# A change to a kernel

A Trainium2 kernel in Tile for eight cores. Each change is traced through the code before it is run; then its result is given, and at the end why.

## The inputs

From the reference program:

~~~python
kernel_name = 'mk_audio_tower_d1_tok_audfeat768_r4_4eade9'
~~~

The reference program's inputs, by name, type and shape, before any split over the cores:

~~~text
x: bfloat16 [128, 125, 192]
L0_tok_gamma: bfloat16 [192]
L0_tok_beta: bfloat16 [192]
L0_tok_w: bfloat16 [192]
L0_tok_b: bfloat16 [1]
L0_attn_w_qkv: bfloat16 [192, 2304]
L0_attn_w_out: bfloat16 [768, 192]
L0_attn_b_out: bfloat16 [192]
L0_ffn_shared_gate: bfloat16 [192, 384]
L0_ffn_shared_up: bfloat16 [192, 384]
L0_ffn_shared_down: bfloat16 [384, 192]
L0_ffn_routed_gate: bfloat16 [3, 192, 384]
L0_ffn_routed_up: bfloat16 [3, 192, 384]
L0_ffn_routed_down: bfloat16 [3, 384, 192]
L0_ffn_router_w: bfloat16 [192, 3]
L0_ffn_routing_bias: bfloat16 [3]
~~~

## The kernel

This version passes the check below.

~~~python
import numpy as np
import ml_dtypes
from contextlib import ExitStack
import concourse.bass as bass
import concourse.tile as tile
from concourse import mybir
BF = mybir.dt.bfloat16
F32 = mybir.dt.float32
ACT = mybir.ActivationFunctionType
ALU = mybir.AluOpType
AX = mybir.AxisListType
ET = mybir.EngineType
NB, NT, KP, D = 16, 125, 87, 192
H, DH, E, I = 12, 64, 3, 384
HP = H // 2
INNER = H * DH
GB = 4
NG = NB // GB
GT = GB * KP
CH = 116
NCH = GT // CH
EPS = 1e-5
NBLK = HP * GB
UB = 5
NU = (NBLK + UB - 1) // UB
TAB_A = "natural_log_exp_and_others"
TAB_B = "silu_and_others"
def input_shard_spec():
    return {"x": (("core_a", "core_b", "hbm"), None, None)}
def kernel(tc, ins, outs):
    nc = tc.nc
    out = outs[0]
    x = ins["x"]
    ident_np = np.eye(128, dtype=np.float32).astype(ml_dtypes.bfloat16)
    iota_np = np.broadcast_to(np.arange(KP, dtype=np.float32), (128, KP)).astype(ml_dtypes.bfloat16)
    cb_np = np.concatenate([ident_np, iota_np], axis=1)
    tri_np = np.where(np.arange(NT)[None, :] < np.arange(128)[:, None], -1e-30, 0.0).astype(np.float32)
    cb_d = nc.inline_tensor(np.ascontiguousarray(cb_np), name="cbf")
    tri_d = nc.inline_tensor(tri_np, name="ctri")
    with ExitStack() as es:
        cp = es.enter_context(tc.sbuf_pool(name="const", bufs=1))
        wk = es.enter_context(tc.sbuf_pool(name="work", bufs=2))
        pp = es.enter_context(tc.psum_pool(name="ps", bufs=4))
        es.enter_context(tc.manual_schedule(engines={ET.PE, ET.Activation}))
        TT = nc.vector.tensor_tensor
        STT = nc.vector.scalar_tensor_tensor
        TS = nc.vector.tensor_scalar
        MM = nc.tensor.matmul
        def ps(dtype=F32):
            return pp.tile([128, 2, 512 if dtype == F32 else 1024], dtype, name="ps2", tag="ps2")
        dma = nc.sync.dma_start
        cb = cp.tile([128, 128 + KP], BF, name="cb")
        tri = cp.tile([128, NT], F32, name="tri")
        x_sb = cp.tile([128, NB, D], BF, name="x_sb")
        gb = cp.tile([128, 3, D], BF, name="gb")
        b0 = cp.tile([128, 1], BF, name="b0")
        xv = x[:, :, :].rearrange("b n d -> n b d")
        def load_x(g):
            dma(out=x_sb[:NT, g * GB:(g + 1) * GB, :], in_=xv[:, g * GB:(g + 1) * GB, :])
        load_x(0)
        dma(out=gb[:, 0, :], in_=ins["L0_tok_gamma"][:].partition_broadcast(128))
        dma(out=gb[:, 1, :], in_=ins["L0_tok_w"][:].partition_broadcast(128))
        dma(out=cb[:, :], in_=cb_d[:, :])
        dma(out=tri[:, :], in_=tri_d[:, :])
        dma(out=gb[:, 2, :], in_=ins["L0_tok_beta"][:].partition_broadcast(128))
        dma(out=b0[:, :], in_=ins["L0_tok_b"][:].partition_broadcast(128))
        wqkv = cp.tile([128, 2, 3 * INNER], BF, name="wqkv")
        dma(out=wqkv[:, 0, :], in_=ins["L0_attn_w_qkv"][0:128, :])
        dma(out=wqkv[64:128, 1, :], in_=ins["L0_attn_w_qkv"][128:192, :])
        load_x(1)
        load_x(2)
        load_x(3)
        ident = cb[:, 0:128]
        iota = cb[:, 128:128 + KP]
        dma(out=x_sb[NT:NT + 1, :, :], in_=ins["L0_attn_b_out"][:].partition_broadcast(NB).unsqueeze(0))
        wout = cp.tile([128, HP, D], BF, name="wout")
        dma(out=wout[:, :, :], in_=ins["L0_attn_w_out"][:, :].rearrange("(a p) d -> p a d", p=128))
        rw = cp.tile([128, 3, E], BF, name="rw")
        rwd = ins["L0_ffn_router_w"]
        dma(out=rw[:, 0, :], in_=rwd[0:128, :])
        dma(out=rw[0:64, 1, :], in_=rwd[128:192, :])
        dma(out=rw[64:128, 1, :], in_=rwd[0:64, :])
        dma(out=rw[:, 2, :], in_=rwd[64:192, :])
        rb = cp.tile([128, E], BF, name="rb")
        dma(out=rb[:, :], in_=ins["L0_ffn_routing_bias"][:].partition_broadcast(128))
        wgu = cp.tile([128, 2, 2, 4, I], BF, name="wgu")
        for j, nm in enumerate(("gate", "up")):
            s = ins["L0_ffn_shared_" + nm]
            r = ins["L0_ffn_routed_" + nm]
            dma(out=wgu[:, 0, j, 0, :], in_=s[0:128, :])
            dma(out=wgu[0:64, 1, j, 0, :], in_=s[128:192, :])
            dma(out=wgu[:, 0, j, 1:4, :], in_=r[:, 0:128, :].rearrange("e k i -> k e i"))
            dma(out=wgu[0:64, 1, j, 1:4, :], in_=r[:, 128:192, :].rearrange("e k i -> k e i"))
        wd = cp.tile([128, 4, 3, D], BF, name="wd")
        dma(out=wd[:, 0, :, :], in_=ins["L0_ffn_shared_down"][:, :].rearrange("(a p) d -> p a d", p=128))
        dma(out=wd[:, 1:4, :, :].rearrange("p e a d -> p (e a) d"),
            in_=ins["L0_ffn_routed_down"][:, :, :].rearrange("e (a p) d -> p (e a) d", p=128))
        ones = cp.tile([128, 64], BF, name="ones")
        epst = cp.tile([128, 1], F32, name="epst")
        P = cp.tile([128, NB, 2 * CH + KP], BF, name="P")
        nc.gpsimd.memset(P[96:128, 0:GB, CH:CH + KP], 1.0)
        nc.gpsimd.memset(wqkv[0:64, 1, :].bitcast(F32), 0.0)
        nc.gpsimd.memset(ones[:, :], 1.0)
        nc.gpsimd.memset(epst[:, :], EPS)
        nc.gpsimd.memset(P[96:128, GB:, CH:CH + KP], 1.0)
        nc.gpsimd.memset(P[:, :, 0:CH], 0.0)
        nc.gpsimd.memset(P[:, :, CH + KP:], 0.0)
        nc.gpsimd.memset(wgu[64:128, 1, :, :, :].bitcast(F32), 0.0)
        nc.scalar.preload_act_table_set(TAB_A)
        gw = cp.tile([128, D], F32, name="gw")
        junk = cp.tile([128, D], F32, name="junk")
        gsum = cp.tile([128, 1], F32, name="gsum")
        bsum = cp.tile([128, 1], F32, name="bsum")
        csum = cp.tile([128, 1], F32, name="csum")
        STT(out=gw[:], in0=gb[:, 0, :], scalar=1.0, in1=gb[:, 1, :], op0=ALU.mult, op1=ALU.mult, accum_out=gsum[:])
        xn = cp.tile([128, NB, D], BF, name="xn")
        rank = cp.tile([128, NB], F32, name="rank")
        sc = cp.tile([128, NB], F32, name="sc")
        rstd = cp.tile([128, NB], F32, name="rstd")
        nmr = cp.tile([128, NB], F32, name="nmr")
        G = [dict() for _ in range(NG)]
        def moments(t, st, n):
            me, mo, ce, co = st[:n, :, 1], st[:n, :, 4], st[:n, :, 2], st[:n, :, 5]
            TT(out=t[:n, 0], in0=me, in1=mo, op=ALU.add)
            TT(out=t[:n, 1], in0=me, in1=mo, op=ALU.subtract)
            TT(out=t[:n, 2], in0=ce, in1=co, op=ALU.add)
            TT(out=t[:n, 1], in0=t[:n, 1], in1=t[:n, 1], op=ALU.mult)
            STT(out=t[:n, 3], in0=t[:n, 1], scalar=D / 4.0, in1=t[:n, 2], op0=ALU.mult, op1=ALU.add)
        def sel_a(g):
            bs = range(g * GB, (g + 1) * GB)
            gs = slice(g * GB, (g + 1) * GB)
            n = NT
            dot = wk.tile([128, GB], F32, name="dot")
            st = wk.tile([128, GB, 6], F32, name="st")
            for i, b in enumerate(bs):
                nc.vector.bn_stats(out=st[:n, i, :], in_=x_sb[:n, b, :])
            t = wk.tile([128, 10, GB], F32, name="tsm")
            moments(t, st, n)
            TS(out=t[:n, 4], in0=t[:n, 3], scalar1=1.0 / D, scalar2=EPS, op0=ALU.mult, op1=ALU.add)
            nc.scalar.activation(out=t[:n, 5], in_=t[:n, 4], func=ACT.Ln)
            nc.scalar.activation(out=t[:n, 6], in_=t[:n, 5], func=ACT.Exp, scale=-0.5)
            for i, b in enumerate(bs):
                STT(out=junk[:n], in0=x_sb[:n, b, :], scalar=1.0, in1=gw[:n], op0=ALU.mult, op1=ALU.mult,
                    accum_out=dot[:n, i:i + 1])
            if g == 0:
                STT(out=junk[:], in0=gb[:, 2, :], scalar=1.0, in1=gb[:, 1, :], op0=ALU.mult, op1=ALU.mult,
                    accum_out=bsum[:])
                TT(out=csum[:], in0=bsum[:], in1=b0[:], op=ALU.add)
            TT(out=t[:n, 7], in0=t[:n, 6], in1=t[:n, 6], op=ALU.mult)
            TT(out=t[:n, 7], in0=t[:n, 7], in1=t[:n, 4], op=ALU.mult)
            TS(out=t[:n, 7], in0=t[:n, 7], scalar1=-0.5, scalar2=1.5, op0=ALU.mult, op1=ALU.add)
            TT(out=rstd[:n, gs], in0=t[:n, 6], in1=t[:n, 7], op=ALU.mult)
            STT(out=nmr[:n, gs], in0=t[:n, 0], scalar=-0.5, in1=rstd[:n, gs], op0=ALU.mult, op1=ALU.mult)
            TT(out=t[:n, 8], in0=dot[:n, :], in1=rstd[:n, gs], op=ALU.mult)
            STT(out=t[:n, 9], in0=nmr[:n, gs], scalar=gsum[:n, 0:1], in1=t[:n, 8], op0=ALU.mult, op1=ALU.add)
            TS(out=sc[:n, gs], in0=t[:n, 9], scalar1=csum[:n, 0:1], scalar2=None, op0=ALU.add)
            s3 = wk.tile([128, 3, GB], BF, name="s3")
            nc.vector.tensor_copy(out=s3[:n, 0], in_=sc[:n, gs])
            TT(out=t[:n, 0], in0=sc[:n, gs], in1=s3[:n, 0], op=ALU.subtract)
            nc.vector.tensor_copy(out=s3[:n, 1], in_=t[:n, 0])
            TT(out=s3[:n, 2], in0=t[:n, 0], in1=s3[:n, 1], op=ALU.subtract)
            G[g]["s3"] = s3
            if g > 0:
                for i, b in enumerate(bs):
                    nc.gpsimd.tensor_scalar(out=xn[:n, b, :], in0=x_sb[:n, b, :], scalar1=rstd[:n, b:b + 1],
                                            scalar2=nmr[:n, b:b + 1], op0=ALU.mult, op1=ALU.add)
        def sel_b(g):
            bs = range(g * GB, (g + 1) * GB)
            n = NT
            s3 = G[g]["s3"]
            srow = ps()
            for i, b in enumerate(bs):
                for k in range(3):
                    MM(srow[:n, 0, i * n:(i + 1) * n], lhsT=s3[:n, k, i:i + 1].to_broadcast([n, n]),
                       rhs=ident[:n, :n], start=(k == 0), stop=(k == 2))
            if g == 0:
                for i, b in enumerate(bs):
                    nc.scalar.activation(out=xn[:n, b, :], in_=x_sb[:n, b, :], func=ACT.Identity,
                                         scale=rstd[:n, b:b + 1], bias=nmr[:n, b:b + 1])
            jk = wk.tile([128, NT], BF, name="jk")
            for i, b in enumerate(bs):
                STT(out=jk[:n], in0=srow[:n, 0, i * n:(i + 1) * n], scalar=sc[:n, b:b + 1], in1=tri[:n],
                    op0=ALU.subtract, op1=ALU.is_gt, accum_out=rank[:n, b:b + 1])
                TS(out=P[:n, b, CH:CH + KP], in0=iota[:n], scalar1=rank[:n, b:b + 1], scalar2=None, op0=ALU.is_equal)
        def sel_c(g):
            n = NT
            gx = ps()
            for i in range(GB):
                b = g * GB + i
                sl = slice(i * KP, (i + 1) * KP)
                MM(gx[:, 0, sl], lhsT=xn[:n, b, 0:128], rhs=P[:n, b, CH:CH + KP], start=True, stop=True)
                MM(gx[:, 1, sl], lhsT=xn[:n, b, 64:192], rhs=P[:n, b, CH:CH + KP], start=True, stop=True)
            G[g]["xnT"] = xnT = wk.tile([128, 2, GT], BF, name="xnT")
            nc.scalar.copy(out=xnT[:], in_=gx[:, :, 0:GT])
        def alloc_qkv(g):
            G[g]["qT"] = wk.tile([128, HP, GT], BF, name="qT")
            G[g]["kT"] = wk.tile([128, HP, GT], BF, name="kT")
            G[g]["V"] = wk.tile([128, GB, INNER], BF, name="V")
            G[g]["oT"] = wk.tile([128, HP, GT], BF, name="oT")
        def qk_unit(g, p):
            xnT = G[g]["xnT"]
            t = ps()
            for j in range(2):
                e0 = j * INNER + p * 128
                for k in range(2):
                    MM(t[:, j, 0:GT], lhsT=wqkv[:, k, e0:e0 + 128], rhs=xnT[:, k, :], start=(k == 0), stop=(k == 1))
            nc.scalar.copy(out=G[g]["qT"][:, p, :], in_=t[:, 0, 0:GT])
            nc.vector.tensor_copy(out=G[g]["kT"][:, p, :], in_=t[:, 1, 0:GT])
        def v_unit(g, b):
            xnT = G[g]["xnT"]
            bs = slice(b * KP, (b + 1) * KP)
            t = ps()
            for j in range(2):
                e0 = 2 * INNER + j * 384
                for k in range(2):
                    MM(t[:KP, j, 0:384], lhsT=xnT[:, k, bs], rhs=wqkv[:, k, e0:e0 + 384], start=(k == 0), stop=(k == 1))
            nc.scalar.copy(out=G[g]["V"][:KP, b, :].rearrange("p (a e) -> p a e", a=2), in_=t[:KP, :, 0:384])
        def qkv_units(g):
            alloc_qkv(g)
            return [lambda p=p: qk_unit(g, p) for p in range(HP)] + [lambda b=b: v_unit(g, b) for b in range(GB)]
        def at_r(g, u):
            qT, kT = G[g]["qT"], G[g]["kT"]
            blks = range(u * UB, min((u + 1) * UB, NBLK))
            nb = len(blks)
            T = ps()
            for i, blk in enumerate(blks):
                p, b = divmod(blk, GB)
                bs = slice(b * KP, (b + 1) * KP)
                for par in range(2):
                    r = slice(par * 64, par * 64 + 64)
                    MM(T[:KP, par, i * KP:(i + 1) * KP], lhsT=kT[r, p, bs], rhs=qT[r, p, bs], start=True, stop=True)
            at = wk.tile([128, 2, UB * KP], BF, name="at", bufs=3)
            nc.scalar.activation(out=at[:KP, :, 0:nb * KP], in_=T[:KP, :, 0:nb * KP], func=ACT.Exp, scale=DH ** -0.5)
            G[g]["at", u] = at
        def at_c(g, u):
            V, oT, at = G[g]["V"], G[g]["oT"], G[g]["at", u]
            blks = range(u * UB, min((u + 1) * UB, NBLK))
            w = len(blks) * KP
            O = ps()
            for i, blk in enumerate(blks):
                p, b = divmod(blk, GB)
                for par in range(2):
                    h = 2 * p + par
                    MM(O[par * 64:par * 64 + 64, 0, i * KP:(i + 1) * KP], lhsT=V[:KP, b, h * 64:(h + 1) * 64],
                       rhs=at[:KP, par, i * KP:(i + 1) * KP], start=True, stop=True)
            for par in range(2):
                MM(O[par * 64:par * 64 + 64, 1, 0:w], lhsT=ones[:KP, :], rhs=at[:KP, par, 0:w], start=True, stop=True)
            lz = wk.tile([128, UB * KP], F32, name="lz")
            rz = wk.tile([128, UB * KP], F32, name="rz")
            nc.scalar.activation(out=lz[:, 0:w], in_=O[:, 1, 0:w], func=ACT.Ln)
            nc.scalar.activation(out=rz[:, 0:w], in_=lz[:, 0:w], func=ACT.Exp, scale=-1.0)
            o0 = u * UB * KP
            TT(out=oT[:].rearrange("p a n -> p (a n)")[:, o0:o0 + w], in0=O[:, 0, 0:w], in1=rz[:, 0:w], op=ALU.mult)
        def attn_units(g):
            units = [lambda: (at_r(g, 0), at_r(g, 1))]
            for u in range(NU):
                def f(u=u):
                    at_c(g, u)
                    if u + 2 < NU:
                        at_r(g, u + 2)
                units.append(f)
            return units
        def wout_units(g):
            hp = ps()
            h = wk.tile([128, NCH, D], F32, name="h")
            st = wk.tile([128, NCH, 6], F32, name="st2")
            G[g]["h"], G[g]["st2"] = h, st
            n = CH
            def unit(c):
                hs = hp[:n, c // 2, (c % 2) * D:(c % 2 + 1) * D]
                t0 = g * GT + c * CH
                bl = list(range(t0 // KP, (t0 + CH - 1) // KP + 1))
                for i, b in enumerate(bl):
                    o = CH + t0 - b * KP
                    MM(hs, lhsT=P[:NT + 1, b, o:o + CH], rhs=x_sb[:NT + 1, b, :], start=(i == 0), stop=False)
                for p in range(HP):
                    MM(hs, lhsT=G[g]["oT"][:, p, c * CH:(c + 1) * CH], rhs=wout[:, p, :], start=False, stop=(p == HP - 1))
                nc.scalar.copy(out=h[:n, c, :], in_=hs)
                nc.vector.bn_stats(out=st[:n, c, :], in_=hs)
            return [lambda c=c: unit(c) for c in range(NCH)]
        def ln2(g):
            n = CH
            h, st = G[g]["h"], G[g]["st2"]
            t = wk.tile([128, 8, NCH], F32, name="tsm2")
            moments(t, st, n)
            nc.scalar.activation(out=t[:n, 4], in_=t[:n, 3], func=ACT.Ln, scale=1.0 / D, bias=epst[:n, 0:1])
            nc.scalar.activation(out=t[:n, 5], in_=t[:n, 4], func=ACT.Exp, scale=-0.5)
            STT(out=t[:n, 6], in0=t[:n, 0], scalar=-0.5, in1=t[:n, 5], op0=ALU.mult, op1=ALU.mult)
            hf = wk.tile([128, NCH, D], F32, name="hf", bufs=1)
            hn = wk.tile([128, NCH, 2 * D], BF, name="hn", bufs=1)
            G[g]["hn"] = hn
            for c in range(NCH):
                TS(out=hf[:n, c, :], in0=h[:n, c, :], scalar1=t[:n, 5, c:c + 1], scalar2=t[:n, 6, c:c + 1],
                   op0=ALU.mult, op1=ALU.add)
            nc.scalar.copy(out=hn[:n, :, 0:D], in_=hf[:n])
            TT(out=hn[:n, :, D:], in0=hf[:n], in1=hn[:n, :, 0:D], op=ALU.subtract)
        def tr(g):
            n = CH
            hn = G[g]["hn"]
            tp = ps(BF)
            for k in range(3):
                for c in range(NCH):
                    o = (k % 2) * GT + c * CH
                    nc.tensor.transpose(tp[:, k // 2, o:o + CH], in_=hn[:n, c, k * 128:(k + 1) * 128],
                                        identity=ident[:n, :n])
            G[g]["hnT"] = hnT = wk.tile([128, 3, GT], BF, name="hnT")
            nc.vector.tensor_copy(out=hnT[:, 0:2, :], in_=tp[:, 0, 0:2 * GT].rearrange("p (a t) -> p a t", a=2))
            nc.vector.tensor_copy(out=hnT[:, 2, :], in_=tp[:, 1, 0:GT])
        def router(g):
            n = CH
            hnT = G[g]["hnT"]
            lp = ps()
            for c in range(NCH):
                for k in range(3):
                    MM(lp[:n, 0, c * E:(c + 1) * E], lhsT=hnT[:, k, c * CH:(c + 1) * CH], rhs=rw[:, k, :],
                       start=(k == 0), stop=(k == 2))
            r = wk.tile([128, 4, NCH, E], F32, name="r")
            m = wk.tile([128, 2, NCH, 1], F32, name="m")
            TT(out=r[:n, 0], in0=lp[:n, 0, 0:NCH * E].rearrange("p (c e) -> p c e", c=NCH),
               in1=rb[:n].unsqueeze(1).to_broadcast([n, NCH, E]), op=ALU.add)
            nc.scalar.activation(out=r[:n, 1], in_=r[:n, 0], func=ACT.Exp, scale=-1.0)
            TS(out=r[:n, 1], in0=r[:n, 1], scalar1=1.0, scalar2=None, op0=ALU.add)
            nc.vector.reciprocal(out=r[:n, 0], in_=r[:n, 1])
            nc.vector.tensor_reduce(out=m[:n, 0], in_=r[:n, 0], axis=AX.X, op=ALU.min)
            TT(out=r[:n, 1], in0=r[:n, 0], in1=m[:n, 0].to_broadcast([n, NCH, E]), op=ALU.not_equal)
            TT(out=m[:n, 1], in0=r[:n, 1, :, 1:2], in1=r[:n, 1, :, 2:3], op=ALU.mult)
            kp = r[:n, 2]
            TS(out=kp[:, :, 0:1], in0=m[:n, 1], scalar1=-1.0, scalar2=1.0, op0=ALU.mult, op1=ALU.add)
            STT(out=kp[:, :, 1:2], in0=m[:n, 1], scalar=1.0, in1=r[:n, 1, :, 2:3], op0=ALU.add, op1=ALU.subtract)
            nc.vector.tensor_copy(out=kp[:, :, 2:3], in_=r[:n, 1, :, 2:3])
            TT(out=r[:n, 1], in0=kp, in1=r[:n, 0], op=ALU.mult)
            nc.vector.tensor_reduce(out=m[:n, 0], in_=r[:n, 1], axis=AX.X, op=ALU.add)
            nc.vector.reciprocal(out=m[:n, 1], in_=m[:n, 0])
            G[g]["cw"] = cw = wk.tile([128, NCH, E], F32, name="cw")
            TT(out=cw[:n], in0=r[:n, 1], in1=m[:n, 1].to_broadcast([n, NCH, E]), op=ALU.mult)
        def gu_units(g):
            G[g]["hT"] = hT = wk.tile([128, 4, 3, GT], BF, name="hT")
            hnT = G[g]["hnT"]
            def unit(e, it):
                gu = ps()
                for j in range(2):
                    for k in range(2):
                        MM(gu[:, j, 0:GT], lhsT=wgu[:, k, j, e, it * 128:(it + 1) * 128], rhs=hnT[:, k, :],
                           start=(k == 0), stop=(k == 1))
                sg = wk.tile([128, GT], BF, name="sg")
                nc.scalar.activation(out=sg[:], in_=gu[:, 0, 0:GT], func=ACT.Silu)
                TT(out=hT[:, e, it, :], in0=gu[:, 1, 0:GT], in1=sg[:], op=ALU.mult)
            return [lambda e=e, it=it: unit(e, it) for e in range(4) for it in range(3)]
        def dn_units(g):
            hT, h, cw = G[g]["hT"], G[g]["h"], G[g]["cw"]
            n = CH
            y = wk.tile([128, NCH, D], BF, name="y")
            def unit(c):
                dn = ps()
                for e in range(4):
                    for it in range(3):
                        MM(dn[:n, e // 2, (e % 2) * D:(e % 2 + 1) * D], lhsT=hT[:, e, it, c * CH:(c + 1) * CH],
                           rhs=wd[:, e, it, :], start=(it == 0), stop=(it == 2))
                a = wk.tile([128, D], F32, name="a")
                TT(out=a[:n], in0=dn[:n, 0, 0:D], in1=h[:n, c, :], op=ALU.add)
                for e in range(1, 4):
                    STT(out=(y[:n, c, :] if e == 3 else a[:n]), in0=dn[:n, e // 2, (e % 2) * D:(e % 2 + 1) * D],
                        scalar=cw[:n, c, e - 1:e], in1=a[:n], op0=ALU.mult, op1=ALU.add)
            return [lambda c=c: unit(c) for c in range(NCH)] + [lambda: send(g, y)]
        def send(g, y):
            ev = cp.tile([128, 8, NCH * D], BF, name=f"ev{g}")
            with tc.collective(replica_groups=[list(range(8))], shared_outs=[ev[:CH]], sems=1) as cc:
                (recv,) = cc.sems
                inc = cc.remote_dma_broadcast_einops(ev[:CH], y[:CH].rearrange("p c d -> p (c d)"), remote_sem=recv,
                                                     repeat="R p f -> S p R f")
                cc.wait_inc(recv, inc, acquire=[ev[:CH]])
            ov = out[:, :, :].rearrange("b k d -> (b k) d").rearrange("(r g c p) d -> g r p c d", r=8, g=NG, c=NCH)
            for r in range(8):
                dma(out=ov[g, r], in_=ev[:CH, r, :].rearrange("p (c d) -> p c d", c=NCH))
        def merge(a, b):
            na, nb = len(a), len(b)
            j = 0
            for i, f in enumerate(a):
                f()
                while j < nb and (j + 1) * na <= (i + 1) * nb:
                    b[j]()
                    j += 1
            for f in b[j:]:
                f()
        sel_a(0)
        sel_b(0)
        sel_c(0)
        sel_a(1)
        q0 = qkv_units(0)
        for f in q0[:8]:
            f()
        sel_b(1)
        for f in q0[8:]:
            f()
        sel_c(1)
        nxt = qkv_units(1)
        fill = nxt[:5]
        nxt = nxt[5:]
        for g in range(NG):
            merge(attn_units(g), fill)
            for f in wout_units(g):
                f()
            ln2(g)
            if g + 2 < NG:
                sel_a(g + 2)
            k = 6 if len(nxt) > 6 else len(nxt)
            for f in nxt[:k]:
                f()
            tr(g)
            if g + 2 < NG:
                sel_b(g + 2)
            router(g)
            nc.scalar.preload_act_table_set(TAB_B)
            merge(gu_units(g), nxt[k:])
            if g + 2 < NG:
                sel_c(g + 2)
            nc.scalar.preload_act_table_set(TAB_A)
            nxt = qkv_units(g + 2) if g + 2 < NG else []
            fill = dn_units(g)
        for f in fill:
            f()
~~~

## The check

Each version is built for the chip and then run in the instruction-level simulator with its race detector on. The run must end, and the outputs must be finite and agree with the reference within bounds. A version can fail by a data race, a semaphore race, a deadlock, NaN or inf, wrong values, a read of memory that it has not written, or a refusal by the build. The simulator fills memory that was never written with NaN and refuses most reads of bytes that still belong to an earlier tile. Tile gives a tile its slot at its first write; tiles of one tag take their slots in the order in which the code first writes them, while other ready work may be reordered; a deadlock over slots is found when the kernel is built.

## Change 1, to the kernel above

~~~diff
--- before.py
+++ after.py
@@ -25,6 +25,7 @@
 NU = (NBLK + UB - 1) // UB
 TAB_A = "natural_log_exp_and_others"
 TAB_B = "silu_and_others"
+LIM = 60.0
 def input_shard_spec():
     return {"x": (("core_a", "core_b", "hbm"), None, None)}
 def kernel(tc, ins, outs):
@@ -102,6 +103,8 @@
         nc.gpsimd.memset(wqkv[0:64, 1, :].bitcast(F32), 0.0)
         nc.gpsimd.memset(ones[:, :], 1.0)
         nc.gpsimd.memset(epst[:, :], EPS)
+        acc = cp.tile([128, UB * KP], F32, name="acc")
+        nc.gpsimd.memset(acc[:, :], 0.0)
         nc.gpsimd.memset(P[96:128, GB:, CH:CH + KP], 1.0)
         nc.gpsimd.memset(P[:, :, 0:CH], 0.0)
         nc.gpsimd.memset(P[:, :, CH + KP:], 0.0)
@@ -249,6 +252,9 @@
             rz = wk.tile([128, UB * KP], F32, name="rz")
             nc.scalar.activation(out=lz[:, 0:w], in_=O[:, 1, 0:w], func=ACT.Ln)
             nc.scalar.activation(out=rz[:, 0:w], in_=lz[:, 0:w], func=ACT.Exp, scale=-1.0)
+            lq = wk.tile([128, UB * KP], F32, name="lq")
+            nc.gpsimd.tensor_tensor(out=lq[:, 0:w], in0=lz[:, 0:w], in1=lz[:, 0:w], op=ALU.mult)
+            nc.gpsimd.tensor_tensor(out=acc[:, 0:w], in0=lq[:, 0:w], in1=acc[:, 0:w], op=ALU.add)
             o0 = u * UB * KP
             TT(out=oT[:].rearrange("p a n -> p (a n)")[:, o0:o0 + w], in0=O[:, 0, 0:w], in1=rz[:, 0:w], op=ALU.mult)
         def attn_units(g):
@@ -260,6 +266,45 @@
                         at_r(g, u + 2)
                 units.append(f)
             return units
+        def attn_max(g, b):
+            qT, kT, V, oT = (G[g][k] for k in ("qT", "kT", "V", "oT"))
+            bs = slice(b * KP, (b + 1) * KP)
+            w = 3 * KP
+            for hf in range(2):
+                S = ps()
+                for j in range(3):
+                    for par in range(2):
+                        r = slice(par * 64, par * 64 + 64)
+                        MM(S[:KP, par, j * KP:(j + 1) * KP], lhsT=qT[r, hf * 3 + j, bs], rhs=kT[r, hf * 3 + j, bs],
+                           start=True, stop=True)
+                nm = wk.tile([128, 2, 3], BF, name="nm", bufs=1)
+                nc.vector.tensor_reduce(out=nm[:KP], in_=S[:KP, :, 0:w].rearrange("p a (j m) -> p a j m", j=3),
+                                        axis=AX.X, op=ALU.max, negate=True)
+                T = ps()
+                for par in range(2):
+                    for j in range(3):
+                        MM(T[:KP, par, j * KP:(j + 1) * KP], lhsT=nm[:KP, par, j:j + 1].to_broadcast([KP, KP]),
+                           rhs=ident[:KP, :KP], start=(j == 0), stop=False, skip_group_check=True)
+                for j in range(3):
+                    for par in range(2):
+                        r = slice(par * 64, par * 64 + 64)
+                        MM(T[:KP, par, j * KP:(j + 1) * KP], lhsT=kT[r, hf * 3 + j, bs], rhs=qT[r, hf * 3 + j, bs],
+                           start=False, stop=True, skip_group_check=True)
+                at = wk.tile([128, 2, UB * KP], BF, name="at", bufs=3)
+                nc.scalar.activation(out=at[:KP, :, 0:w], in_=T[:KP, :, 0:w], func=ACT.Exp, scale=DH ** -0.5)
+                O = ps()
+                for j in range(3):
+                    for par in range(2):
+                        h = 2 * (hf * 3 + j) + par
+                        MM(O[par * 64:par * 64 + 64, 0, j * KP:(j + 1) * KP], lhsT=V[:KP, b, h * 64:(h + 1) * 64],
+                           rhs=at[:KP, par, j * KP:(j + 1) * KP], start=True, stop=True)
+                for par in range(2):
+                    MM(O[par * 64:par * 64 + 64, 1, 0:w], lhsT=ones[:KP, :], rhs=at[:KP, par, 0:w],
+                       start=True, stop=True)
+                rz = wk.tile([128, UB * KP], F32, name="rz")
+                nc.vector.reciprocal(out=rz[:, 0:w], in_=O[:, 1, 0:w])
+                TT(out=oT[:, hf * 3:hf * 3 + 3, bs], in0=O[:, 0, 0:w].rearrange("p (j n) -> p j n", j=3),
+                   in1=rz[:, 0:w].rearrange("p (j n) -> p j n", j=3), op=ALU.mult)
         def wout_units(g):
             hp = ps()
             h = wk.tile([128, NCH, D], F32, name="h")
@@ -346,10 +391,11 @@
                 nc.scalar.activation(out=sg[:], in_=gu[:, 0, 0:GT], func=ACT.Silu)
                 TT(out=hT[:, e, it, :], in0=gu[:, 1, 0:GT], in1=sg[:], op=ALU.mult)
             return [lambda e=e, it=it: unit(e, it) for e in range(4) for it in range(3)]
-        def dn_units(g):
+        def dn_units(g, last=False):
             hT, h, cw = G[g]["hT"], G[g]["h"], G[g]["cw"]
             n = CH
-            y = wk.tile([128, NCH, D], BF, name="y")
+            y = wk.tile([128, NCH * D + 2], BF, name="y")
+            yv = y[:, 0:NCH * D].rearrange("p (c d) -> p c d", c=NCH)
             def unit(c):
                 dn = ps()
                 for e in range(4):
@@ -359,19 +405,26 @@
                 a = wk.tile([128, D], F32, name="a")
                 TT(out=a[:n], in0=dn[:n, 0, 0:D], in1=h[:n, c, :], op=ALU.add)
                 for e in range(1, 4):
-                    STT(out=(y[:n, c, :] if e == 3 else a[:n]), in0=dn[:n, e // 2, (e % 2) * D:(e % 2 + 1) * D],
+                    STT(out=(yv[:n, c, :] if e == 3 else a[:n]), in0=dn[:n, e // 2, (e % 2) * D:(e % 2 + 1) * D],
                         scalar=cw[:n, c, e - 1:e], in1=a[:n], op0=ALU.mult, op1=ALU.add)
-            return [lambda c=c: unit(c) for c in range(NCH)] + [lambda: send(g, y)]
-        def send(g, y):
-            ev = cp.tile([128, 8, NCH * D], BF, name=f"ev{g}")
-            with tc.collective(replica_groups=[list(range(8))], shared_outs=[ev[:CH]], sems=1) as cc:
+            us = [lambda c=c: unit(c) for c in range(NCH)]
+            if last:
+                return [lambda: flag(y)] + us + [lambda: send(g, y, NCH * D + 2)]
+            return us + [lambda: send(g, y)]
+        def flag(y):
+            am = wk.tile([128, 1], F32, name="am", bufs=1)
+            nc.vector.tensor_reduce(out=am[:], in_=acc[:], axis=AX.X, op=ALU.max)
+            TS(out=y[:CH, NCH * D:NCH * D + 1], in0=am[:CH], scalar1=LIM * LIM, scalar2=0.0, op0=ALU.is_lt, op1=ALU.is_equal)
+        def send(g, y, w=NCH * D):
+            ev = G[g]["ev"]
+            with tc.collective(replica_groups=[list(range(8))], shared_outs=[ev[:CH, :, 0:w]], sems=1) as cc:
                 (recv,) = cc.sems
-                inc = cc.remote_dma_broadcast_einops(ev[:CH], y[:CH].rearrange("p c d -> p (c d)"), remote_sem=recv,
+                inc = cc.remote_dma_broadcast_einops(ev[:CH, :, 0:w], y[:CH, 0:w], remote_sem=recv,
                                                      repeat="R p f -> S p R f")
-                cc.wait_inc(recv, inc, acquire=[ev[:CH]])
+                cc.wait_inc(recv, inc, acquire=[ev[:CH, :, 0:w]])
             ov = out[:, :, :].rearrange("b k d -> (b k) d").rearrange("(r g c p) d -> g r p c d", r=8, g=NG, c=NCH)
             for r in range(8):
-                dma(out=ov[g, r], in_=ev[:CH, r, :].rearrange("p (c d) -> p c d", c=NCH))
+                dma(out=ov[g, r], in_=ev[:CH, r, 0:NCH * D].rearrange("p (c d) -> p c d", c=NCH))
         def merge(a, b):
             na, nb = len(a), len(b)
             j = 0
@@ -382,6 +435,8 @@
                     j += 1
             for f in b[j:]:
                 f()
+        for g in range(NG):
+            G[g]["ev"] = cp.tile([128, 8, NCH * D + 2], BF, name=f"ev{g}")
         sel_a(0)
         sel_b(0)
         sel_c(0)
@@ -416,6 +471,35 @@
                 sel_c(g + 2)
             nc.scalar.preload_act_table_set(TAB_A)
             nxt = qkv_units(g + 2) if g + 2 < NG else []
+            if g == NG - 1:
+                break
             fill = dn_units(g)
+        fill = dn_units(NG - 1, True)
         for f in fill:
             f()
+        bp = ps()
+        MM(bp[:1, 0, 0:8], lhsT=ones[:CH, 0:1], rhs=G[NG - 1]["ev"][:CH, :, NCH * D:NCH * D + 1].rearrange("p r o -> p (r o)"),
+           start=True, stop=True)
+        bad = cp.tile([1, 1], mybir.dt.int32, name="bad")
+        nbf = cp.tile([1, 1], F32, name="nbf")
+        nc.vector.tensor_reduce(out=nbf[:], in_=bp[:1, 0, 0:8], axis=AX.X, op=ALU.add)
+        nc.vector.tensor_copy(out=bad[:], in_=nbf[:])
+        nbad = nc.values_load(bad[:1, :1], min_val=0, max_val=8 * 128)
+        with tc.If(nbad > 0):
+            for g in range(NG):
+                sel_c(g)
+                for f in qkv_units(g):
+                    f()
+                for b in range(GB):
+                    attn_max(g, b)
+                for f in wout_units(g):
+                    f()
+                ln2(g)
+                tr(g)
+                router(g)
+                nc.scalar.preload_act_table_set(TAB_B)
+                for f in gu_units(g):
+                    f()
+                nc.scalar.preload_act_table_set(TAB_A)
+                for f in dn_units(g):
+                    f()
~~~

### Trace

1. Hunks in order.
   - `LIM = 60.0`: a constant.
   - `acc`: a new const tile [128, 435] F32, memset on GpSimd.
   - `at_c`: new tag `lq` (F32, two slots) and two GpSimd `tensor_tensor` instructions, one into `lq`, one into `acc`.
   - `attn_max`: a second attention form; `ps2` tiles S, T, O; new tag `nm`; reuses `at` and `rz`.
   - `dn_units`: `y` becomes flat [128, 578] BF, with view `yv` over columns 0..575; a `last` variant puts `flag` first.
   - `flag`: tile `am`; writes one column of `y`.
   - `send`: takes a width `w`; `ev` now comes from `G[g]["ev"]`, [128, 8, 578].
   - Main: `ev` tiles made up front; the last group's `dn_units` runs with `last=True`; then matmul into `bp`, `nbf`, `bad`, `values_load`, and an `If` holding a full recomputation.

2. Constants. GT = 4·87 = 348, CH = 116, NCH = 3, so NCH·D = 576 and the wide send is 578. NBLK = 24, UB = 5, NU = 5; units 0 to 3 have w = 435 and unit 4 has w = 348.

3. `acc`. Who writes it before the first read? `nc.gpsimd.memset(acc[:, :], 0.0)` covers all 128×435. Each `at_c` reads `lz[:, 0:w]`, written in full by the Ln activation from O, whose 128 partitions the two `par` matmuls fill. `lq[:, 0:w]` is written by the first GpSimd instruction and read by the second on the same partitions. All operands are SBUF, which GpSimd can reach; none is PSUM. Twenty units add up, and Tile orders the read and write of `acc` against each other. Closed.

4. Space. `acc` adds 1740 bytes, `lq` 3480, `ev` 4·8·2·2 = 128, the rest a few bytes. The large tiles come to about 92 KiB for const and 90 KiB for work against about 208 KiB usable, so the growth is small. Closed.

5. `flag`. `am` is the maximum over all of `acc`, all written. `TS(out=y[:CH, NCH * D:NCH * D + 1], ... op0=ALU.is_lt, op1=ALU.is_equal)` gives 1 then 0 when am < 3600, else 0 then 1. With a normal log-sum near ln 87 ≈ 4.5, one square is about 20 and twenty of them about 400, so the flag is plausibly 0. It writes exactly column 576, rows 0..115.

6. `y` for the last group. `return [lambda: flag(y)] + us + [lambda: send(g, y, NCH * D + 2)]`. The units c = 0, 1, 2 write through `yv[:n, c, :]`: columns 0..191, 192..383, 384..575. The flag writes column 576. Is column 577 written anywhere under this tile? The slice `NCH * D:NCH * D + 1` ends before 577, `yv` ends at 576, and no memset of `y` exists.

7. Who reads column 577? In `send`, w = 578: `cc.remote_dma_broadcast_einops(ev[:CH, :, 0:w], y[:CH, 0:w], ...)`. The source slice is columns 0..577 of rows 0..115, so 116 elements of column 577 are read. Tag `y` has two slots: g = 0 and 2 in one, g = 1 and 3 in the other. The g = 3 tile takes the slot of g = 1; that tile wrote only 0..575 and its own send read `y[:CH, 0:576]`. So the two bytes at column 577 hold whatever lay there before, under this tile name never written: fill NaN, or bytes of an earlier owner.

8. Could the unread destination excuse it? The later reader is `G[NG - 1]["ev"][:CH, :, NCH * D:NCH * D + 1]`, column 576 only, and the output DMA takes `ev[:CH, r, 0:NCH * D]`. Column 577 therefore never reaches an arithmetic result. The read by the broadcast itself nevertheless covers it, on every core and on every schedule, before the `If` is met. The check lists a read of memory not written as a fault of its own.

9. `bp`, `bad`. `MM(bp[:1, 0, 0:8], lhsT=ones[:CH, 0:1], rhs=ev column 576)` sums 116 rows per sender; the column is written by the wide send for all 8 blocks. The reduction of 8 fits max 928 ≤ 1024. `nbf` F32 to `bad` int32 is a Vector copy. Since every core receives the same eight blocks, all cores take the same branch. Closed.

10. `attn_max` PSUM groups. S: each 87-column output is started and stopped once, nothing accumulates. T: for `par` = 0 and 1 the bank is `par`; `start=(j == 0)` clears that bank's bits, so j = 1, 2 overwrite, and the later products with `start=False` add where bits are set. The Trainium skill's PSUM page gives exactly this: one clearing matmul per bank, later groups on disjoint columns overwrite. Each query's negative maximum lands along column n, matching T's [key, query] layout. S, T and O are three of four `ps2` slots, each released after its reader. Closed.

11. The `If` body. `sel_c` reads `xn` and `P`, both persistent. `dn_units(g)` there has `last=False`, so its sends are 576 wide and leave column 577 out. Whether the builder takes a collective inside an `If` is not shown by the printed lines. With the flag at 0 the body does not execute.

12. First `ev` uses: groups 0 to 2 fill columns 0..575 and read the same, so nothing further opens there.

13. Weighing. The recomputation path, the groups in T and the flag arithmetic trace cleanly. The one certain departure is the wide send reading `y[:CH, 577]`, which no line writes; it is met on every schedule at the last group's collective. If the simulator only copies such bytes without looking, the rest would pass. The forecast is a failure as a read of unwritten memory, with a NaN report on the way as the nearest alternative.

Verdict before the run: it reads memory that it has not written, or goes out of bounds (chance of passing: 23 in 100).

### Result

The version read memory that it had not written, or went out of bounds.

~~~text
concourse.bass_interp.WorkerFailure: Worker process crashed during simulation: 1 (exit code 1), 2 (exit code 1), 3 (exit code 1), 4 (exit code 1), 5 (exit code 1), 6 (exit code 1), 7 (exit code 1), 8 (exit code 1)
Worker 1 raised RuntimeError: Attempt to read data for sbuf tensor y_2350 (id: 255) accessed memory that's partially uninitialized
(The other workers' errors are in this exception's `raised`, and on stderr.)
~~~

## Trying a fix

Steps 6 and 7 found this fault: the uninitialized part of `y_2350` is likely `y[:CH, 577]` of the last group, inside the 578-wide send. The flag's write must cover both added columns. Widening it keeps the even width that `ev` and `send` share.

~~~diff
--- before.py
+++ after.py
@@ -415,5 +415,6 @@
             am = wk.tile([128, 1], F32, name="am", bufs=1)
             nc.vector.tensor_reduce(out=am[:], in_=acc[:], axis=AX.X, op=ALU.max)
-            TS(out=y[:CH, NCH * D:NCH * D + 1], in0=am[:CH], scalar1=LIM * LIM, scalar2=0.0, op0=ALU.is_lt, op1=ALU.is_equal)
+            TS(out=y[:CH, NCH * D:NCH * D + 2], in0=am[:CH].to_broadcast([CH, 2]), scalar1=LIM * LIM, scalar2=0.0,
+               op0=ALU.is_lt, op1=ALU.is_equal)
         def send(g, y, w=NCH * D):
             ev = G[g]["ev"]
~~~

The three units write columns 0..575 and the flag now writes 576 and 577, so every element of `y[:CH, 0:578]` is written before the send. The stride-zero input reads only `am`, and the sizes are unchanged. The risk lies after the send: the matmul into `bp`, `values_load`, and counts announced inside the untaken `If` were hidden by the crash. The build already accepted them, which favours a pass. Chance of passing: 77 in 100.

The patched version passed the check.

The pass confirms that writing column 577 removes the fault, which cures it: the bytes sent are now defined. It adds no order and gives up nothing. The forecast's "untaken `If`" is not shown, since no result prints the flag or `bad`. The cause's "must cover both added columns" is too strong: sending 577 columns would also leave the unwritten column out, though that was not tried. The patched version was not run on a chip.

## Why change 1 failed

The rule comes from the check: a send like this one may not read memory that was never written, whether or not a consumer uses the value. Before the change the send took `y[:CH]` with 576 columns, all written by the three units.

On a chip. Two stray bytes per row would be copied into column 577 of `ev`, and the code reads only `ev[:CH, r, 0:NCH * D]` and column 576. That is not run.

The trace in hindsight. The forecast was right, and steps 6 and 7 decided it. Step 5's "maximum over all of `acc`" is loose: the reduction along X gives one maximum per partition, and `flag` tests only the first 116. Step 7 left open "fill NaN, or bytes of an earlier owner"; the message says uninitialized. Step 11 left open whether a collective may stand inside an `If`; that the simulation began settles that the build accepted it, and the patched version keeps it. Step 5's value near 400 for the largest sum rests on assumed scores near zero, so whether the `If` body ran in the patched version is not shown.

To carry over. When a tile is widened to carry a flag beside the data, compare the columns the send reads with the union of the columns written under that tile's name, padding columns included, even if no consumer uses them.
